# A change to a kernel

A Trainium2 kernel in Tile. Each change is traced through the code before it is run; then its result is given, and at the end why.

## The inputs

From the reference program:

~~~python
kernel_name = 'mk_gnn_preln_d4_gnn_r16_f88f90'
~~~

The reference program's inputs, by name, type and shape:

~~~text
x: float32 [6250, 128]
src: int32 [206250]
dst: int32 [206250]
edge_weight: float32 [206250]
L0_gnn_W1: float32 [128, 128]
L0_gnn_b1: float32 [128]
L0_gnn_W2: float32 [128, 128]
L0_gnn_b2: float32 [128]
L1_gnn_Wl: float32 [128, 128]
L1_gnn_bl: float32 [128]
L1_gnn_Wr: float32 [128, 128]
L1_gnn_gn_weight: float32 [128]
L1_gnn_gn_bias: float32 [128]
L1_gnn_mean_scale: float32 [128]
L2_gnn_x_clique: float32 [3125, 128]
L2_gnn_W: float32 [128, 128]
L2_gnn_b: float32 [128]
L3_gnn_W_in: float32 [128, 128]
L3_gnn_b_in: float32 [128]
L3_gnn_W_msg: float32 [128, 128]
L3_gnn_W_ih: float32 [384, 128]
L3_gnn_b_ih: float32 [384]
L3_gnn_W_hh: float32 [384, 128]
L3_gnn_b_hh: float32 [384]
L3_gnn_W_out: float32 [128, 128]
L3_gnn_b_out: float32 [128]
~~~

## The kernel

This version passes the check below. Parts that the changes do not touch are left out, as marked.

~~~python
from contextlib import ExitStack
from itertools import chain
import concourse.bass as bass
import concourse.tile as tile
from concourse import mybir
from concourse._compat import with_exitstack
from concourse.masks import make_identity
F32 = mybir.dt.float32
I32 = mybir.dt.int32
BF16 = mybir.dt.bfloat16
AF = mybir.ActivationFunctionType
ALU = mybir.AluOpType
DVE = mybir.EngineType.DVE
P = 128
D = 128
N = 6250
NB = -(-N // P)
NR = N - (NB - 1) * P
NPAD = NB * P
# ... lines 20 to 22 left out
NC = EC + 1
NQ = 3125
# ... lines 25 to 28 left out
GB = 4
GROUPS = [(g, min(GB, NB - g)) for g in range(0, NB, GB)]
EPS = 1e-5
@with_exitstack
def general(ctx: ExitStack, tc: tile.TileContext, a: dict, out: bass.AP):
    nc = tc.nc
    const = ctx.enter_context(tc.tile_pool(name="const", bufs=1))
    state = ctx.enter_context(tc.tile_pool(name="state", bufs=1))
    small = ctx.enter_context(tc.tile_pool(name="small", bufs=3))
    dram = ctx.enter_context(tc.tile_pool(name="dram", bufs=1, space=bass.MemoryType.DRAM))
    psum = ctx.enter_context(tc.tile_pool(name="psum", bufs=2, space=bass.MemoryType.PSUM))
# ... lines 40 to 47 left out
    before = const.tile([P, P], F32, name="before")
    nc.vector.tensor_scalar(before, iota_f, iota_p, None, op0=ALU.is_gt)
# ... lines 50 to 59 left out
    with tc.tile_pool(name="sort", bufs=1) as sort, tc.tile_pool(name="scan", bufs=2) as scan:
# ... lines 61 to 78 left out
        def place(key, pay, row, blocks):
# ... lines 80 to 86 left out
            for b in range(NB):
                m = scan.tile([P, NC], F32, name="mask")
                nc.vector.tensor_scalar(m, hi, float(b), None, op0=ALU.is_equal, op1=ALU.add,
                                        accum_out=count[:, b : b + 1])
            p_off = psum.tile([P, NB], F32, name="pA")
            nc.tensor.matmul(p_off, before, count, start=True, stop=True)
            first = small.tile([P, NB], F32, name="first")
# ... lines 94 to 102 left out
            p_base = psum.tile([P, NB], F32, name="pA")
# ... lines 104 to 112 left out
            iota_t = scan.tile([NB, NSTP], F32, name="run")
# ... lines 114 to 119 left out
                p_blk = psum.tile([1, 512], F32, name="pA")
# ... lines 121 to 124 left out
            slot = scan.tile([P, NC], F32, name="slot", bufs=1)
            nc.vector.memset(slot, 0.0)
            for b in range(NB):
                m = scan.tile([P, NC], F32, name="mask")
                nc.vector.tensor_scalar(m, hi, float(b), None, op0=ALU.is_equal)
                run = scan.tile([P, NC], F32, name="run")
# ... lines 131 to 139 left out
        def scatter(table, blank_dma, row, pay, edges, key):
            sync = mybir.DependencyInfo(mybir.DependencyClass.Sync, mybir.DependencyReason.DATA)
            dmas = []
            for c in range(NC):
# ... lines 144 to 149 left out
                tc.add_manual_dep(s.ins, blank_dma.ins.name, sync, reason="over the blank table")
                dmas.append(s)
            back = nc.sync.dma_start(edges, table.rearrange("(p t) k -> p t k", p=P))
            for s in dmas:
                tc.add_manual_dep(back.ins, s.ins.name, sync, reason="every row")
# ... lines 155 to 160 left out
    def weights(name, k=D, n=D):
        t = const.tile([k, n], F32, name=name)
        nc.scalar.dma_start(t, a[name])
        return t
    w1, w2, wl, wr, wc = (weights(n) for n in ("W1T", "W2T", "WlT", "WrT", "WcT"))
    w_in, w_msg, w_out = (weights(n) for n in ("W_inT", "W_msg", "W_outT"))
    w_ih, w_hh = weights("W_ihT", D, 3 * D), weights("W_hhT", D, 3 * D)
    b12, bl, b_out = weights("b12", 2), weights("bl", 1), weights("b_out", 1)
    b_in, b_ih, b_hh = weights("b_in", D, 1), weights("b_ih", D, 3), weights("b_hh", D, 3)
    b_rz = const.tile([P, 2], F32, name="b_rz")
    nc.vector.tensor_add(b_rz, b_ih[:, :2], b_hh[:, :2])
    def row_everywhere(name):
        t = const.tile([P, D], F32, name=name)
        nc.scalar.dma_start(t, a[name].to_broadcast([P, D]))
        return t
    mean_scale, gn_weight = row_everywhere("mean_scale"), row_everywhere("gn_weight")
    gn_bias, bc = row_everywhere("gn_bias"), row_everywhere("bc")
    b_res = const.tile([P, D], F32, name="b_res")
    nc.vector.tensor_add(b_res, gn_bias, bc)
    work = ctx.enter_context(tc.tile_pool(name="work", bufs=2))
    ring = ctx.enter_context(tc.tile_pool(name="ring", bufs=6))
    late = ctx.enter_context(tc.tile_pool(name="late", bufs=1))
    agg = late.tile([P, NPAD], F32, name="agg")
# ... lines 184 to 186 left out
    deg2 = late.tile([P, NB], F32, name="deg2")
    def rows(table, g, nb):
        return table[g * P : (g + nb) * P, :].rearrange("(b p) f -> p b f", p=P)
    def bcast(t, nb):
        return t[:, None, :].to_broadcast([P, nb, D])
    def flat(t):
        return t.rearrange("p b f -> p (b f)")
    def norm(g, nb, table):
        stats = small.tile([P, GB, 6], F32, name="stats")
        mv = small.tile([P, GB, 2], F32, name="mv")
        for j in range(nb):
            nc.vector.bn_stats(stats[:, j, :], x[:, g + j, :])
            nc.vector.bn_aggr(mv[:, j, :], stats[:, j, :])
        std = small.tile([P, GB], F32, name="std")
        nc.vector.tensor_scalar(std[:, :nb], mv[:, :nb, 1], EPS, None, op0=ALU.add)
        nc.scalar.activation(std[:, :nb], std[:, :nb], AF.Sqrt)
        rstd = small.tile([P, GB], F32, name="rstd")
        nc.vector.reciprocal(rstd[:, :nb], std[:, :nb])
        shift = small.tile([P, GB], F32, name="shift")
        nc.vector.scalar_tensor_tensor(shift[:, :nb], mv[:, :nb, 0], -1.0, rstd[:, :nb],
                                       op0=ALU.mult, op1=ALU.mult)
        for j in range(nb):
            nc.scalar.activation(h[:, g + j, :], x[:, g + j, :], AF.Relu,
                                 bias=shift[:, j : j + 1], scale=rstd[:, j : j + 1])
        if table is not None:
            nc.sync.dma_start(rows(table, g, nb), h[:, g : g + nb, :])
    def gather(tag, table, edges, blocks, acc, weighted, deg):
# ... lines 214 to 216 left out
        at = []
        for s in range(NST):
            if s % 4 == 0:
                _, at = nc.values_load_multi_w_load_instructions(
# ... lines 221 to 235 left out
            p = psum.tile([P, P + 1], F32, name="pS")
# ... lines 237 to 248 left out
        p = psum.tile([P, GB * P], F32, name="pT")
# ... lines 250 to 256 left out
    for g, nb in GROUPS:
# ... lines 258 to 266 left out
    for g, nb in GROUPS:
        norm(g, nb, node0)
    gather("0", node0, edges1, blocks1, agg, True, None)
    for g, nb in GROUPS:
        cols = slice(g * P, (g + nb) * P)
        w = nb * P
        pt = transposed(g, nb)
        inter = work.tile([P, GB * P], F32, name="wa")
        nc.vector.tensor_mul(inter[:, :w], agg[:, cols], pt[:, :w])
        po = psum.tile([P, GB * P], F32, name="pA")
# ... lines 277 to 281 left out
        full = work.tile([P, GB * P], F32, name="wb")
        nc.scalar.copy(full[:, :w], po[:, :w])
        leaky = work.tile([P, GB * P], F32, name="wc")
        nc.vector.scalar_tensor_tensor(leaky[:, :w], po[:, :w], 0.2, full[:, :w],
                                       op0=ALU.mult, op1=ALU.max)
        xg = flat(x[:, g : g + nb, :])
# ... lines 288 to 294 left out
    p_sum = psum.tile([P, D], F32, name="pS")
    for g, nb in GROUPS:
        w = nb * P
        pt = transposed(g, nb)
        ht = work.tile([P, GB * P], F32, name="wa")
        nc.scalar.copy(ht[:, :w], pt[:, :w])
        pa = psum.tile([P, GB * D], F32, name="pA")
        pb = psum.tile([P, GB * D], F32, name="pB")
        mean = work.tile([P, GB * D], F32, name="wb")
# ... lines 304 to 317 left out
    center = const.tile([P, D], F32, name="center")
    nc.vector.scalar_tensor_tensor(center, p_sum, 1.0 / N, mean_scale, op0=ALU.mult, op1=ALU.mult)
    p_sq = psum.tile([P, D], F32, name="pS")
    for g, nb in GROUPS:
        w = nb * P
        nc.vector.tensor_sub(f[:, g : g + nb, :], f[:, g : g + nb, :], bcast(center, nb))
        sq = work.tile([P, GB, D], F32, name="wb")
# ... lines 325 to 329 left out
    gain = const.tile([P, D], F32, name="gain")
# ... lines 331 to 334 left out
    hh = other
    for g, nb in GROUPS:
        cols = slice(g * P, (g + nb) * P)
        w = nb * P
        pa = psum.tile([P, GB * D], F32, name="pA")
        mean = work.tile([P, GB, D], F32, name="wb")
# ... lines 341 to 345 left out
        xg, hg, fg = (t[:, g : g + nb, :] for t in (x, h, f))
        nc.vector.tensor_mul(fg, fg, bcast(gain, nb))
        nc.gpsimd.tensor_tensor(hg, hg, bcast(b_res, nb), op=ALU.add)
# ... lines 349 to 353 left out
        ht = work.tile([P, GB * P], F32, name="wa")
# ... lines 355 to 358 left out
        pm = psum.tile([P, GB * D], F32, name="pA")
        for j in range(nb):
            nc.tensor.matmul(pm[:, j * D : (j + 1) * D], hh[:, (g + j) * P : (g + j + 1) * P],
                             w_msg, start=True, stop=True)
        msg = work.tile([P, GB, D], F32, name="wc")
# ... lines 364 to 366 left out
    for g, nb in GROUPS:
        cols = slice(g * P, (g + nb) * P)
        w = nb * P
        gates = []
        for i in range(2):
            pg = psum.tile([P, GB * P], F32, name="pA")
# ... lines 373 to 375 left out
            gate = work.tile([P, GB * P], F32, name=("wa", "wb")[i])
# ... lines 377 to 381 left out
        p_hn = psum.tile([P, GB * P], F32, name="pB")
# ... lines 383 to 386 left out
        new = work.tile([P, GB * P], F32, name="wc")
        nc.scalar.activation(new[:, :w], r[:, :w], AF.Tanh, bias=b_ih[:, 2:3])
        rest = hh[:, cols]
# ... lines 390 to 392 left out
        po = psum.tile([P, GB * D], F32, name="pT")
# ... lines 394 to 397 left out
        xg = flat(x[:, g : g + nb, :])
# ... lines 399 to 405 left out
WN = 2
H = P // WN
SB = 2
SW = SB * P
STRIPS = [(k, min(SB, NB - k * SB)) for k in range(-(-NB // SB))]
NS = len(STRIPS)
TW = 16
TI = 2
PW = 4
PT = 4
CB = 4
NQB = -(-NQ // P)
CHUNKS = [(g, min(CB, n - g)) for b, n in ((0, NQB), (NQB, NB)) for g in range(b, n, CB)]
NCH = len(CHUNKS)
CHUNK_OF = {g + j: (c, j) for c, (g, nb) in enumerate(CHUNKS) for j in range(nb)}
KB = 7
KQ = 5
# ... lines 423 to 425 left out
def fast(ctx: ExitStack, tc: tile.TileContext, a: dict, out: bass.AP, flag: bass.AP):
    nc = tc.nc
    const = ctx.enter_context(tc.tile_pool(name="f_const", bufs=1))
    dram = ctx.enter_context(tc.tile_pool(name="f_dram", bufs=1, space=bass.MemoryType.DRAM))
    small = ctx.enter_context(tc.tile_pool(name="f_small", bufs=3))
# ... lines 431 to 439 left out
    def weights(pool, name, k=D, n=D):
        t = pool.tile([k, n], F32, name="f_" + name)
        nc.scalar.dma_start(t, a[name])
        return t
    w1, w2, wr = (weights(const, n) for n in ("W1T", "W2T", "WrT"))
    def row_everywhere(pool, name, of):
        t = pool.tile([P, D], F32, name="f_" + name)
        nc.scalar.dma_start(t, of.to_broadcast([P, D]))
        return t
# ... lines 449 to 451 left out
    def bcast(t, nb):
        return t[:, None, :].to_broadcast([P, nb, D])
    cnt_d = dram.tile([NCH, P, CB, NB * P], BF16, name="cnt_d")
    cntT_d = dram.tile([P, NQB, NPAD], BF16, name="cntT_d")
    u_d = dram.tile([NPAD, D], F32, name="u_d")
    f_d = dram.tile([NPAD, D], F32, name="f_d")
    h_d = dram.tile([NPAD, D], F32, name="h_d")
    x_d = dram.tile([NPAD, D], F32, name="x_d")
    smp_d = dram.tile([NSMP, 1], I32, name="smp_d")
    deg_d = dram.tile([NS, P, WN], F32, name="deg_d")
    def rows(table, g, nb):
        return table[g * P : (g + nb) * P, :].rearrange("(b p) f -> p b f", p=P)
# ... lines 464 to 473 left out
    def norm(xs, hs, nb):
        stats = small.tile([P, CB, 6], F32, name="f_stats")
        mv = small.tile([P, CB, 2], F32, name="f_mv")
        for j in range(nb):
            nc.vector.bn_stats(stats[:, j, :], xs[:, j, :])
            nc.vector.bn_aggr(mv[:, j, :], stats[:, j, :])
        std = small.tile([P, CB], F32, name="f_std")
        nc.vector.tensor_scalar(std[:, :nb], mv[:, :nb, 1], EPS, None, op0=ALU.add)
        yield
        nc.scalar.activation(std[:, :nb], std[:, :nb], AF.Sqrt)
        yield
        rstd = small.tile([P, CB], F32, name="f_rstd")
        nc.vector.reciprocal(rstd[:, :nb], std[:, :nb])
        shift = small.tile([P, CB], F32, name="f_shift")
        nc.vector.scalar_tensor_tensor(shift[:, :nb], mv[:, :nb, 0], -1.0, rstd[:, :nb],
                                       op0=ALU.mult, op1=ALU.mult)
        yield
        for j in range(nb):
            nc.scalar.activation(hs[:, j, :], xs[:, j, :], AF.Relu,
                                 bias=shift[:, j : j + 1], scale=rstd[:, j : j + 1])
    def split(eng, parts, src, rest):
        eng.tensor_copy(parts[0], src)
        eng.tensor_tensor(rest, src, parts[0], op=ALU.subtract)
        eng.tensor_copy(parts[1], rest)
        eng.tensor_tensor(parts[2], rest, parts[1], op=ALU.subtract)
    def halves(eng, parts, src):
        eng.tensor_copy(parts[0], src)
        eng.tensor_tensor(parts[1], src, parts[0], op=ALU.subtract)
    with ExitStack() as bx:
        def pool(name, bufs):
            return bx.enter_context(tc.tile_pool(name="b_" + name, bufs=bufs))
        keep = pool("keep", 1)
        psum = bx.enter_context(tc.tile_pool(name="b_psum", bufs=1, space=bass.MemoryType.PSUM))
        smp = keep.tile([P, NSMP], mybir.dt.int16, name="smp")
        with tc.tile_pool(name="b_first", bufs=1) as first:
# ... lines 509 to 527 left out
        pay, hot, work = pool("pay", 2), pool("hot", 2), pool("work", 1)
        edge = pool("edge", 2)
        cnts, turned, once = pool("cnts", 2), pool("turned", 3), pool("once", 1)
# ... lines 531 to 534 left out
        def prepare(k):
# ... lines 536 to 539 left out
            at = small.tile([P, 1], F32, name="at")
# ... lines 541 to 544 left out
            line = once.tile([P, P], I32, name="line")
# ... lines 546 to 557 left out
            same = once.tile([P, P], BF16, name="same")
# ... lines 559 to 561 left out
            for h, half in halves_of:
# ... lines 563 to 566 left out
                node = small.tile([P, 1], F32, name="node")
# ... lines 568 to 571 left out
                yield
                here = deg[:, k, h : h + 1]
                nc.vector.tensor_scalar(same[:, half], dst[:, half], node, None, op0=ALU.is_equal,
                                        op1=ALU.add, accum_out=here)
# ... lines 576 to 579 left out
            yield
            nc.vector.tensor_scalar(same[:, half], dst[:, half], node, None, op0=ALU.is_equal,
                                    op1=ALU.add, accum_out=deg[:, k, WN - 1 : WN])
            for (h, half), node in zip(halves_of, nodes):
                nc.vector.tensor_scalar(other[:, half], dst[:, half], node, float(2 * P),
                                        op0=ALU.not_equal, op1=ALU.mult)
            sb = once.tile([P, P], I32, name="sb")
            nc.vector.tensor_scalar(sb, src, 7, None, op0=ALU.arith_shift_right)
            nc.vector.tensor_tensor(vals[:, 1, :], other, sb, op=ALU.add)
            sl = once.tile([P, P], I32, name="sl")
            nc.vector.tensor_scalar(sl, src, P - 1, None, op0=ALU.bitwise_and)
            nc.vector.tensor_copy(vals[:, 0, :], sl)
            rest = once.tile([P, P], F32, name="rest")
            split(nc.gpsimd, [vals[:, i, :] for i in (2, 3, 4)], wgt, rest)
            yield
# ... lines 595 to 598 left out
            parts = pay.tile([P, P // TI, 3, TI], BF16, name="by_edge")
            for t, i in ((keys, 0), (parts, 2)):
                to = pv[:, i : i + t.shape[2], :].rearrange("p i (q t) -> p q i t", t=TI)
                nc.scalar.copy(t, to)
            by_edge = keys, parts
            yield by_edge
        tq = TW // TI
        def one_hots(by_edge, t0):
            of = slice(t0 // TI, t0 // TI + tq)
            keys, parts = (t[:, of, :, None, :] for t in by_edge)
            def at(i, n):
                return keys[:, :, i].to_broadcast([P, tq, n, TI])
            def count_up(n):
                return iota[:, None, :n, :].to_broadcast([P, tq, n, TI])
# ... lines 613 to 616 left out
            nc.vector.tensor_tensor(k_hot[:, :, 1:], k_hot[:, :, :1].to_broadcast([P, tq, 3, NB, TI]),
                                    parts.to_broadcast([P, tq, 3, NB, TI]), op=ALU.mult)
            return s_hot, k_hot
        def count(w0, hots, cnt, edge_w):
            s_hot, k_hot = hots
            pk = psum.tile([P, WN, 512], F32, name="pK", bufs=3)
            for i in range(PW):
                (u, t), o = divmod(w0 % TW + i, TI), 2 * NB * i
                for j in (0, 2, 3):
                    for h in range(WN):
                        r = slice(h * H, (h + 1) * H)
                        if j:
                            to, rhs = slice(o + NB, o + 2 * NB), k_hot[r, u, j, :, t]
                        else:
                            to, rhs = slice(o, o + 2 * NB), k_hot[r, u, :2, :, t]
# ... lines 632 to 635 left out
            for i, m in enumerate((cnt[:, :, n0 % P : n0 % P + nn], edge_w[:, :, n0 : n0 + nn])):
                nc.scalar.copy(m.rearrange("p b (i h) -> p b i h", h=WN), by_block[:, i])
        def turn():
            kept = None
            for g in range(NQB):
                c, i = CHUNK_OF[g]
                for q in range(0, NB, 7):
                    tt = turned.tile([P, 7, P], BF16, name="tt")
                    nc.sync.dma_start_transpose(tt, cnt_d[c, :, i, q * P : (q + 7) * P])
                    if kept:
                        nc.sync.dma_start(*kept)
                    kept = cntT_d[:, g, q * P : (q + 7) * P], flat(tt)
                    yield
            nc.sync.dma_start(*kept)
        pieces = -(-SW // (WN * PW * PT))
        def layer0(k, nb, edge_w):
            g, w = k * SB, nb * P
            pl = psum.tile([P, SW], F32, name="pL")
            for i in range(pieces):
# ... lines 655 to 657 left out
                if i + 1 == pieces:
                    agg = work.tile([P, SW], F32, name="agg")
                    nc.scalar.copy(agg[:, :w], pl[:, :w])
                    ends.append(finish0(g, nb, agg))
                yield
        def finish0(g, nb, agg):
# ... lines 664 to 667 left out
            inter = work.tile([P, SW], F32, name="inter")
            nc.vector.tensor_mul(inter[:, :w], agg[:, :w], pt[:, :w])
            xs = work.tile([P, SB, D], F32, name="xs0")
            load_x(xs, g, nb)
            yield
            po = psum.tile([P, SW], F32, name="pD")
            for j in range(nb):
                s = slice(j * P, (j + 1) * P)
                nc.tensor.matmul(po[:, s], agg[:, s], w1, start=True, stop=False)
                nc.tensor.matmul(po[:, s], inter[:, s], w2, start=False, stop=True)
            full = work.tile([P, SW], F32, name="full")
            nc.vector.tensor_add(full[:, :w].rearrange("p (b f) -> p b f", f=D),
                                 po[:, :w].rearrange("p (b f) -> p b f", f=D), bcast(b12, nb))
            nc.vector.scalar_tensor_tensor(full[:, :w], full[:, :w], 0.2, full[:, :w],
                                           op0=ALU.mult, op1=ALU.max)
            nc.vector.tensor_add(flat(xs[:, :nb, :]), flat(xs[:, :nb, :]), full[:, :w])
            h1 = work.tile([P, SB, D], F32, name="h1")
            yield from norm(xs, h1, nb)
            nc.gpsimd.tensor_tensor(xs[:, :nb, :], xs[:, :nb, :], h1[:, :nb, :], op=ALU.add)
            nc.sync.dma_start(rows(u_d, g, nb), xs[:, :nb, :])
            nc.sync.dma_start(rows(h_d, g, nb), h1[:, :nb, :])
            yield
# ... lines 690 to 692 left out
            ht = work.tile([P, SW], F32, name="ht0")
            nc.scalar.copy(ht[:, :w], pt[:, :w])
            yield
            pf = psum.tile([P, SW], F32, name="pD")
            for j in range(nb):
                s = slice(j * P, (j + 1) * P)
                nc.tensor.matmul(pf[:, s], ht[:, s], wr, start=True, stop=True)
            fs = work.tile([P, SB, D], F32, name="fs")
            nc.vector.tensor_add(fs[:, :nb, :], pf[:, :w].rearrange("p (b f) -> p b f", f=D),
                                 bcast(bl, nb))
            nc.sync.dma_start(rows(f_d, g, nb), fs[:, :nb, :])
        for by_edge in prepare(0):
            pass
        before, ends, hots, turns = norms(), [], one_hots(by_edge, 0), turn()
        edges = prepare(1)
        next(edges)
        def strip(k, nb):
            nonlocal before, edges, by_edge, hots
            edge_w = edge.tile([P, NB, SW], F32, name="edge_w")
            end = ends.pop() if ends else iter(())
            last, piece, following = nb * P // WN, 0, None
            for w0 in range(0, last, PW):
                if w0 % TW == 0:
                    now, t1 = hots, w0 + TW
                    if t1 < last:
                        hots = one_hots(by_edge, t1)
                    elif following:
                        hots = one_hots(following, 0)
                if w0 * WN % P == 0:
                    cnt = cnts.tile([P, NB, P], BF16, name="cnt")
                count(w0, now, cnt, edge_w)
                g, w1 = k * SB + w0 * WN // P, w0 + PW
                if w1 * WN % P == 0:
                    c, i = CHUNK_OF[g]
                    nc.sync.dma_start(cnt_d[c, :, i, :], flat(cnt))
                if w1 % (PW * PT) and w1 < last:
                    continue
                if piece != 6:
                    next(end, None)
                if piece in (1, 3, 5):
                    next(edges, None)
                elif piece == 6:
                    following = next(edges, None)
                next(before, None)
                if piece == 7 and k + 2 < NS:
                    edges = prepare(k + 2)
                    next(edges)
                if k and piece < 8:
                    next(turns, None)
                piece += 1
            by_edge = following
            for _ in chain(before, end):
                pass
            before = layer0(k, nb, edge_w)
        strip(*STRIPS[0])
        with tc.manual_schedule():
            for k, nb in STRIPS[1:-1]:
                strip(k, nb)
        strip(*STRIPS[-1])
        end = ends.pop()
        for _ in before:
            next(end, None)
        for _ in chain(end, ends.pop(), turns):
            pass
        nc.sync.dma_start(deg_d.rearrange("s p w -> p s w"), deg)
        found = small.tile([P, 1], F32, name="found")
        nc.vector.tensor_reduce(found, deg, axis=mybir.AxisListType.XY, op=ALU.add)
        p_all = psum.tile([1, 1], F32, name="pL")
        nc.tensor.matmul(p_all, found, ones[:, :1], start=True, stop=True)
        nc.vector.tensor_copy(flag, p_all)
    late = ctx.enter_context(tc.tile_pool(name="f_late", bufs=1))
    ring = ctx.enter_context(tc.tile_pool(name="f_ring", bufs=3))
# ... lines 765 to 846 stand in the diff
            nc.gpsimd.tensor_tensor(total[:, :full, :], total[:, :full, :], blocks[:, :full, :], op=ALU.add)
        if full < nb:
            last = total[:NR, full, :]
            nc.gpsimd.tensor_tensor(last, last, blocks[:NR, full, :], op=ALU.add)
    def over_all(total):
        p = psum.tile([P, D], F32, name="pS")
# ... lines 853 to 921 stand in the diff
                                           inv2[:, g + j : g + j + 1], x[:, j, :],
                                           op0=ALU.mult, op1=ALU.add)
            nc.vector.scalar_tensor_tensor(x[:, j, :], last_out,
# ... lines 925 to 957 stand in the diff
            gate = work.tile([P, CB * P], F32, name=("wb", "wc")[i])
# ... lines 959 to 983 stand in the diff
            nc.sync.dma_start(rows(out, g, nb), x[:, :nb, :])
        else:
# ... lines 986 to 991 stand in the diff
        flag = keep.tile([1, 1], I32, name="flag")
        fast(tc, a, out, flag)
        found = nc.values_load(flag[0:1, 0:1], min_val=0, max_val=2 * E,
                               skip_runtime_bounds_check_because="a count of edges, each at most twice")
        with tc.If(found != E):
            general(tc, a, out)
def kernel(**inputs):
    import numpy as np
    import concourse.bacc as bacc
    from concourse.bass_utils import run_bass_kernel_spmd
    v = {k: np.asarray(t) for k, t in inputs.items()}
    arrays = {
        "x": v["x"],
        "src": v["src"],
        "dst": v["dst"],
        "edge_weight": v["edge_weight"],
        "W1T": v["L0_gnn_W1"].T,
        "W2T": v["L0_gnn_W2"].T,
        "b12": np.stack([v["L0_gnn_b1"], v["L0_gnn_b2"]]),
        "WlT": v["L1_gnn_Wl"].T,
        "WrT": v["L1_gnn_Wr"].T,
        "bl": v["L1_gnn_bl"][None, :],
        "gn_weight": v["L1_gnn_gn_weight"][None, :],
        "gn_bias": v["L1_gnn_gn_bias"][None, :],
        "mean_scale": v["L1_gnn_mean_scale"][None, :],
        "x_clique": v["L2_gnn_x_clique"],
        "WcT": v["L2_gnn_W"].T,
        "bc": v["L2_gnn_b"][None, :],
        "W_inT": v["L3_gnn_W_in"].T,
        "b_in": v["L3_gnn_b_in"][:, None],
        "W_msg": v["L3_gnn_W_msg"],
        "W_ihT": v["L3_gnn_W_ih"].T,
        "b_ih": v["L3_gnn_b_ih"].reshape(3, D).T,
        "W_hhT": v["L3_gnn_W_hh"].T,
        "b_hh": v["L3_gnn_b_hh"].reshape(3, D).T,
        "W_outT": v["L3_gnn_W_out"].T,
        "b_out": v["L3_gnn_b_out"][None, :],
    }
    arrays = {f"in_{k}": np.ascontiguousarray(t) for k, t in arrays.items()}
    nc = bacc.Bacc("TRN2", target_bir_lowering=False, num_devices=1)
    aps = {
        k[3:]: nc.dram_tensor(k, t.shape, mybir.dt.from_np(t.dtype), kind="ExternalInput").ap()
        for k, t in arrays.items()
    }
    out = nc.dram_tensor("out", (N, D), F32, kind="ExternalOutput").ap()
    with tile.TileContext(nc) as tc:
# ... lines 1038 to 1040 left out
~~~

## The check

Each version is built for the chip and then run in the instruction-level simulator with its race detector on. The run must end, and the outputs must be finite and agree with the reference within bounds. A version can fail by a data race, a semaphore race, a deadlock, NaN or inf, wrong values, a read of memory that it has not written, or a refusal by the build. The simulator fills memory that was never written with NaN and refuses most reads of bytes that still belong to an earlier tile. Tile gives a tile its slot at its first write; tiles of one tag take their slots in the order in which the code first writes them, while other ready work may be reordered; a deadlock over slots is found when the kernel is built. The race detector takes semaphore waits and drains, with what follows from them, as order. Queue order serves between TensorE's matmuls and transposes, except in the row-tile case below; on another engine it does not order a compute instruction's write after an earlier compute instruction's read, whatever the distance. It also counts as data races, when nothing orders them, two engines on one PSUM bank and 32-partition quadrant, reads included; two matmuls from different row tiles of one tiling mode into one bank and quadrant; and two Pool instructions in which different Q7 cores both read or both write the same 16 partitions, the cores being counted from each operand's start partition. A wait on an engine's compute instruction covers its earlier compute instructions. Most reads of SBUF or PSUM bytes last written under another tensor's name are refused, padding included.

## Change 1, to the kernel above

~~~diff
--- before.py
+++ after.py
@@ -765,82 +765,64 @@
     wide = ctx.enter_context(tc.tile_pool(name="f_wide", bufs=2))
     work = ctx.enter_context(tc.tile_pool(name="f_work", bufs=2))
     psum = ctx.enter_context(tc.tile_pool(name="f_psum", bufs=1, space=bass.MemoryType.PSUM))
-    def dense(parts, by_node, seen=None):
+    def dense(parts, by_node, seen=None, ahead=None):
         last, step, dve = (NB, KB, 4) if by_node else (NQB, KQ, 3)
-        for c, (g, nb) in enumerate(CHUNKS):
-            w = nb * P
-            acc = psum.tile([P, CB * P], F32, name="acc", bufs=2)
-            for q in range(0, last, step):
-                if by_node:
-                    t = ring.tile([P, CB, KB, P], BF16, name="ring")
-                    nc.sync.dma_start(t[:, :nb].rearrange("p b k n -> p b (k n)"),
-                                      cnt_d[c, :, :nb, q * P : (q + KB) * P])
-                    t = t[:, :nb].rearrange("p b k n -> p k b n")
+        def bring(c, g, nb, q):
+            if ahead and c == 0:
+                ahead(q + step)
+            if by_node:
+                t = ring.tile([P, CB, KB, P], BF16, name="ring")
+                nc.sync.dma_start(t[:, :nb].rearrange("p b k n -> p b (k n)"),
+                                  cnt_d[c, :, :nb, q * P : (q + KB) * P])
+                t = t[:, :nb].rearrange("p b k n -> p k b n")
+            else:
+                t = ring.tile([P, KQ, CB, P], BF16, name="ring")
+                nc.sync.dma_start(t[:, :, :nb].rearrange("p k b n -> p k (b n)"),
+                                  cntT_d[:, q : q + KQ, g * P : (g + nb) * P])
+                t = t[:, :, :nb]
+            some = wide.tile([P, 4, CB, P], F32R, name="some")
+            others = wide.tile([P, 3, CB, P], F32R, name="others")
+            if seen is None:
+                nc.vector.tensor_copy(some[:, :dve, :nb], t[:, :dve])
+                nc.scalar.copy(others[:, : step - dve, :nb], t[:, dve:])
+            rhs = [some[:, i, :nb] if i < dve else others[:, i - dve, :nb] for i in range(step)]
+            for i in range(step if seen is not None else 0):
+                total = seen[:, c, q + i : q + i + 1]
+                if i < dve:
+                    nc.vector.tensor_scalar(rhs[i], t[:, i], 1.0, None, op0=ALU.mult,
+                                            op1=ALU.add, accum_out=total)
                 else:
-                    t = ring.tile([P, KQ, CB, P], BF16, name="ring")
-                    nc.sync.dma_start(t[:, :, :nb].rearrange("p k b n -> p k (b n)"),
-                                      cntT_d[:, q : q + KQ, g * P : g * P + w])
-                    t = t[:, :, :nb]
-                some = wide.tile([P, 4, CB, P], F32R, name="some")
-                others = wide.tile([P, 3, CB, P], F32R, name="others")
-                if seen is None:
-                    nc.vector.tensor_copy(some[:, :dve, :nb], t[:, :dve])
-                    nc.scalar.copy(others[:, : step - dve, :nb], t[:, dve:])
-                for i in range(step):
-                    rhs = some[:, i, :nb] if i < dve else others[:, i - dve, :nb]
-                    if seen is not None:
-                        total = seen[:, c, q + i : q + i + 1]
-                        if i < dve:
-                            nc.vector.tensor_scalar(rhs, t[:, i], 1.0, None, op0=ALU.mult,
-                                                    op1=ALU.add, accum_out=total)
-                        else:
-                            nc.scalar.activation(rhs, t[:, i], AF.Copy, accum_out=total)
-                    for j in range(2):
-                        nc.tensor.matmul(acc[:, :w], parts[:, q + i, j, :], rhs,
-                                         start=q + i + j == 0, stop=q + i + j == last)
-            yield g, nb, acc
-    h_parts = late.tile([P, NB, 2, D], F32R, name="parts")
-    fh = late.tile([P, NPAD], F32, name="fh")
-    f = fh.rearrange("p (b f) -> p b f", f=D)
-    for i, (g, nb) in enumerate(GROUPS):
-        nc.sync.dma_start(f[:, g : g + nb, :], rows(h_d, g, nb))
-        halves(nc.vector, [h_parts[:, g : g + nb, i, :] for i in range(2)], f[:, g : g + nb, :])
-    deg2 = late.tile([P, NCH, NB], F32, name="deg2")
-    layer1 = dense(h_parts, True, deg2)
-    first = next(layer1)
-    for g, nb in GROUPS:
-        nc.sync.dma_start(f[:, g : g + nb, :], rows(f_d, g, nb))
-    wl, wc, w_in = (weights(late, n) for n in ("WlT", "WcT", "W_inT"))
-    w_msg, w_out = (weights(late, n) for n in ("W_msg", "W_outT"))
-    w_ih, w_hh = weights(late, "W_ihT", D, 3 * D), weights(late, "W_hhT", D, 3 * D)
-    b_in = weights(late, "b_in", D, 1)
-    b_ih, b_hh = weights(late, "b_ih", D, 3), weights(late, "b_hh", D, 3)
-    b_rz = late.tile([P, 2], F32, name="f_b_rz")
-    nc.vector.tensor_add(b_rz, b_ih[:, :2], b_hh[:, :2])
-    mean_scale, gn_weight, gn_bias, bc, b_out = (
-        row_everywhere(late, n, a[n]) for n in ("mean_scale", "gn_weight", "gn_bias", "bc", "b_out"))
-    b_res = late.tile([P, D], F32, name="f_b_res")
-    nc.vector.tensor_add(b_res, gn_bias, bc)
-    inv1 = late.tile([P, NS * SB], F32, name="inv1")
-    with nc.allow_non_contiguous_dma(reason="one number for each node, once"):
-        nc.sync.dma_start(inv1, deg_d.rearrange("s p w -> (s p w)").rearrange("(b p) -> p b", p=P))
-    nc.vector.tensor_scalar(inv1, inv1, 1.0, None, op0=ALU.max)
-    nc.vector.reciprocal(inv1, inv1)
-    q_parts = late.tile([P, NQB, 2, D], F32R, name="q_parts")
-    for g in range(0, NQB, GB):
-        nb = min(GB, NQB - g)
-        xq = work.tile([P, GB, D], F32, name="xq")
-        n = min(NQ - g * P, nb * P)
-        if n < nb * P:
-            nc.sync.dma_start(xq[:, nb - 1, :], a["x_clique"][NQ - 1 :, :].to_broadcast([P, D]))
-        if n >= P:
-            nc.sync.dma_start(xq[:, : n // P, :], rows(a["x_clique"], g, n // P))
-        if n % P:
-            nc.sync.dma_start(xq[: n % P, nb - 1, :], a["x_clique"][NQ - n % P :, :])
-        halves(nc.gpsimd, [q_parts[:, g : g + nb, i, :] for i in range(2)], xq[:, :nb, :])
-    last_row = late.tile([P, 1], F32, name="last_row")
-    with nc.allow_non_contiguous_dma(reason="one row, once"):
-        nc.sync.dma_start(last_row, a["x_clique"][NQ - 1 :, :].rearrange("o f -> f o"))
+                    nc.scalar.activation(rhs[i], t[:, i], AF.Copy, accum_out=total)
+            return rhs
+        steps = [(c, g, nb, q) for c, (g, nb) in enumerate(CHUNKS) for q in range(0, last, step)]
+        ready = bring(*steps[0])
+        yield
+        for n, (c, g, nb, q) in enumerate(steps):
+            now = ready
+            if n + 1 < len(steps):
+                ready = bring(*steps[n + 1])
+            if q == 0:
+                acc = psum.tile([P, CB * P], F32, name="acc", bufs=2)
+            for i in range(step):
+                for j in range(2):
+                    nc.tensor.matmul(acc[:, : nb * P], parts[:, q + i, j, :], now[i],
+                                     start=q + i + j == 0, stop=q + i + j == last)
+            yield (g, nb, acc) if q + step == last else None
+    running, waiting = [], []
+    def between(free=True):
+        running[:] = [work for work in running if next(work, work) is not work]
+        if free and waiting and len(running) < 3:
+            running.append(waiting.pop(0))
+    def run(layer, end, chores=()):
+        chores = iter(chores)
+        for done in layer:
+            between()
+            for chore in next(chores, ()):
+                chore()
+            if done:
+                work = end(*done)
+                next(work)
+                waiting.append(work)
     def over_nodes(total, blocks, g, nb):
         full = nb if g + nb < NB else nb - 1
         if full:
@@ -853,69 +835,127 @@
         for j in range(CB):
             nc.tensor.matmul(p, ones, total[:, j, :], start=j == 0, stop=j == CB - 1)
         return p
+    h_parts = late.tile([P, NB, 2, D], F32R, name="parts")
+    fh = late.tile([P, NPAD], F32, name="fh")
+    f = fh.rearrange("p (b f) -> p b f", f=D)
+    to_split = list(GROUPS)
+    def h_up_to(q):
+        while to_split and to_split[0][0] < q:
+            g, nb = to_split.pop(0)
+            nc.sync.dma_start(f[:, g : g + nb, :], rows(h_d, g, nb))
+            halves(nc.vector, [h_parts[:, g : g + nb, i, :] for i in range(2)], f[:, g : g + nb, :])
+    deg2 = late.tile([P, NCH, NB], F32, name="deg2")
+    inv1 = late.tile([P, NS * SB], F32, name="inv1")
+    wl, wc, w_in, w_msg, w_out = (late.tile([P, D], F32, name="f_" + n)
+                                  for n in ("WlT", "WcT", "W_inT", "W_msg", "W_outT"))
+    w_ih, w_hh = (late.tile([P, 3 * D], F32, name="f_" + n) for n in ("W_ihT", "W_hhT"))
+    b_in = late.tile([P, 1], F32, name="f_b_in")
+    b_ih, b_hh = (late.tile([P, 3], F32, name="f_" + n) for n in ("b_ih", "b_hh"))
+    b_rz = late.tile([P, 2], F32, name="f_b_rz")
+    mean_scale, gn_weight, gn_bias, bc, b_out = (
+        late.tile([P, D], F32, name="f_" + n) for n in ("mean_scale", "gn_weight", "gn_bias", "bc", "b_out"))
+    b_res = late.tile([P, D], F32, name="f_b_res")
+    def load(t, n):
+        return lambda: nc.sync.dma_start(t, a[n])
+    def load_row(t, n):
+        return lambda: nc.sync.dma_start(t, a[n].to_broadcast([P, D]))
+    def inverse_degrees():
+        with nc.allow_non_contiguous_dma(reason="one number for each node, once"):
+            nc.sync.dma_start(inv1, deg_d.rearrange("s p w -> (s p w)").rearrange("(b p) -> p b", p=P))
+        nc.vector.tensor_scalar(inv1, inv1, 1.0, None, op0=ALU.max)
+        nc.vector.reciprocal(inv1, inv1)
+    def load_f(g, nb):
+        return lambda: nc.sync.dma_start(f[:, g : g + nb, :], rows(f_d, g, nb))
+    q_parts = late.tile([P, NQB, 2, D], F32R, name="q_parts")
+    def load_q(g):
+        def go():
+            nb = min(GB, NQB - g)
+            xq = work.tile([P, GB, D], F32, name="xq", bufs=1)
+            n = min(NQ - g * P, nb * P)
+            if n < nb * P:
+                nc.sync.dma_start(xq[:, nb - 1, :], a["x_clique"][NQ - 1 :, :].to_broadcast([P, D]))
+            if n >= P:
+                nc.sync.dma_start(xq[:, : n // P, :], rows(a["x_clique"], g, n // P))
+            if n % P:
+                nc.sync.dma_start(xq[: n % P, nb - 1, :], a["x_clique"][NQ - n % P :, :])
+            halves(nc.gpsimd, [q_parts[:, g : g + nb, i, :] for i in range(2)], xq[:, :nb, :])
+        return go
+    last_row = late.tile([P, 1], F32, name="last_row")
+    def load_last():
+        with nc.allow_non_contiguous_dma(reason="one row, once"):
+            nc.sync.dma_start(last_row, a["x_clique"][NQ - 1 :, :].rearrange("o f -> f o"))
     f_sum = late.tile([P, CB, D], F32, name="f_sum")
-    nc.gpsimd.memset(f_sum, 0.0)
-    for g, nb, acc in chain((first,), layer1):
-        w = nb * P
-        agg = work.tile([P, CB * P], F32, name="wa")
+    sq_sum = late.tile([P, CB, D], F32, name="sq_sum")
+    center, gain, last_out = (late.tile([P, D], F32, name=n) for n in ("center", "gain", "last_out"))
+    inv2, to_last = (late.tile([P, NB], F32, name=n) for n in ("inv2", "to_last"))
+    last_rows = late.tile([P, P], F32, name="last_rows")
+    def copied(acc, w):
+        agg = work.tile([P, CB * P], F32, name="wa", bufs=5)
         nc.scalar.copy(agg[:, :w], acc[:, :w])
+        return agg
+    def times(agg, weight, nb):
         pa = psum.tile([P, CB * D], F32, name="pA")
         for j in range(nb):
             s = slice(j * D, (j + 1) * D)
-            nc.tensor.matmul(pa[:, s], agg[:, s], wl, start=True, stop=True)
+            nc.tensor.matmul(pa[:, s], agg[:, s], weight, start=True, stop=True)
+        return pa
+    def end1(g, nb, acc):
+        agg = copied(acc, nb * P)
+        yield
+        pa = times(agg, wl, nb)
         for j in range(nb):
             nc.vector.scalar_tensor_tensor(f[:, g + j, :], pa[:, j * D : (j + 1) * D],
                                            inv1[:, g + j : g + j + 1], f[:, g + j, :],
                                            op0=ALU.mult, op1=ALU.add)
+        yield
         fg = flat(f[:, g : g + nb, :])
         nc.scalar.activation(fg, fg, AF.Gelu)
         over_nodes(f_sum, f[:, g : g + nb, :], g, nb)
-    p_sum = over_all(f_sum)
-    center = late.tile([P, D], F32, name="center")
-    nc.vector.scalar_tensor_tensor(center, p_sum, 1.0 / N, mean_scale, op0=ALU.mult, op1=ALU.mult)
-    last_rows = late.tile([P, P], F32, name="last_rows")
-    nc.vector.tensor_copy(last_rows, last_row.to_broadcast([P, P]))
-    p_last = psum.tile([P, D], F32, name="pS")
-    nc.tensor.matmul(p_last, last_rows, wc, start=True, stop=True)
-    last_out = late.tile([P, D], F32, name="last_out")
-    nc.scalar.copy(last_out, p_last)
-    inv2 = late.tile([P, NB], F32, name="inv2")
-    by_source = deg2.rearrange("p d s -> p s d")
-    nc.vector.tensor_reduce(inv2, by_source, axis=mybir.AxisListType.X, op=ALU.add)
-    nc.vector.tensor_scalar(inv2, inv2, 1.0, None, op0=ALU.max)
-    nc.vector.reciprocal(inv2, inv2)
-    to_last = late.tile([P, NB], F32, name="to_last")
-    nc.vector.tensor_reduce(to_last, by_source[:, :, -(-NQB // CB) :], axis=mybir.AxisListType.X, op=ALU.add)
-    nc.vector.tensor_mul(to_last, to_last, inv2)
-    sq_sum = late.tile([P, CB, D], F32, name="f_sum")
-    nc.gpsimd.memset(sq_sum, 0.0)
-    for g, nb in GROUPS:
-        nc.vector.tensor_sub(f[:, g : g + nb, :], f[:, g : g + nb, :], bcast(center, nb))
-        sq = work.tile([P, GB, D], F32, name="wb")
-        nc.scalar.activation(sq[:, :nb, :], f[:, g : g + nb, :], AF.Square)
-        over_nodes(sq_sum, sq, g, nb)
-    p_sq = over_all(sq_sum)
-    gain = late.tile([P, D], F32, name="gain")
-    nc.vector.tensor_scalar(gain, p_sq, 1.0 / N, EPS, op0=ALU.mult, op1=ALU.add)
-    nc.scalar.activation(gain, gain, AF.Sqrt)
-    nc.vector.reciprocal(gain, gain)
-    nc.vector.tensor_mul(gain, gain, gn_weight)
-    m_parts = late.tile([P, NB, 2, D], F32R, name="parts")
+    def graph_norm():
+        yield
+        yield
+        p_sum = over_all(f_sum)
+        nc.vector.scalar_tensor_tensor(center, p_sum, 1.0 / N, mean_scale, op0=ALU.mult, op1=ALU.mult)
+        yield
+        nc.vector.tensor_copy(last_rows, last_row.to_broadcast([P, P]))
+        p_last = psum.tile([P, D], F32, name="pS")
+        nc.tensor.matmul(p_last, last_rows, wc, start=True, stop=True)
+        nc.scalar.copy(last_out, p_last)
+        for i, (g, nb) in enumerate(GROUPS):
+            nc.vector.tensor_sub(f[:, g : g + nb, :], f[:, g : g + nb, :], bcast(center, nb))
+            sq = work.tile([P, GB, D], F32, name="wb")
+            nc.scalar.activation(sq[:, :nb, :], f[:, g : g + nb, :], AF.Square)
+            over_nodes(sq_sum, sq, g, nb)
+            if i % 2:
+                yield
+        by_source = deg2.rearrange("p d s -> p s d")
+        nc.vector.tensor_reduce(inv2, by_source, axis=mybir.AxisListType.X, op=ALU.add)
+        nc.vector.tensor_scalar(inv2, inv2, 1.0, None, op0=ALU.max)
+        nc.vector.reciprocal(inv2, inv2)
+        nc.vector.tensor_reduce(to_last, by_source[:, :, -(-NQB // CB) :], axis=mybir.AxisListType.X, op=ALU.add)
+        nc.vector.tensor_mul(to_last, to_last, inv2)
+        yield
+        yield
+        p_sq = over_all(sq_sum)
+        nc.vector.tensor_scalar(gain, p_sq, 1.0 / N, EPS, op0=ALU.mult, op1=ALU.add)
+        nc.scalar.activation(gain, gain, AF.Sqrt)
+        yield
+        nc.vector.reciprocal(gain, gain)
+        nc.vector.tensor_mul(gain, gain, gn_weight)
+    m_parts = h_parts
     hh = fh
-    for g, nb, acc in dense(q_parts, False):
+    def end2(g, nb, acc):
         w = nb * P
         cols = slice(g * P, g * P + w)
-        agg = work.tile([P, CB * P], F32, name="wa")
-        nc.scalar.copy(agg[:, :w], acc[:, :w])
-        pa = psum.tile([P, CB * D], F32, name="pA")
-        for j in range(nb):
-            s = slice(j * D, (j + 1) * D)
-            nc.tensor.matmul(pa[:, s], agg[:, s], wc, start=True, stop=True)
+        agg = copied(acc, w)
+        yield
+        pa = times(agg, wc, nb)
         x = work.tile([P, CB, D], F32, name="x")
         xg, fg = x[:, :nb, :], f[:, g : g + nb, :]
         nc.sync.dma_start(xg, rows(u_d, g, nb))
         nc.gpsimd.tensor_tensor(xg, xg, bcast(b_res, nb), op=ALU.add)
         nc.vector.tensor_mul(fg, fg, bcast(gain, nb))
+        yield
         nc.vector.tensor_add(xg, xg, fg)
         for j in range(nb):
             nc.vector.scalar_tensor_tensor(x[:, j, :], pa[:, j * D : (j + 1) * D],
@@ -925,33 +965,42 @@
                                            to_last[:, g + j : g + j + 1], x[:, j, :],
                                            op0=ALU.mult, op1=ALU.add)
         h = work.tile([P, CB, D], F32, name="wb")
-        for _ in norm(xg, h, nb):
+        steps = norm(xg, h, nb)
+        next(steps)
+        yield
+        next(steps)
+        yield
+        for _ in steps:
             pass
         nc.gpsimd.tensor_tensor(xg, xg, bcast(b_out, nb), op=ALU.add)
         nc.sync.dma_start(rows(x_d, g, nb), xg)
+        yield
         pt = psum.tile([P, CB * P], F32, name="pT")
         for j in range(nb):
             nc.tensor.transpose(pt[:, j * P : (j + 1) * P], h[:, j, :], ident)
         ht = work.tile([P, CB * P], F32, name="wc")
         nc.scalar.copy(ht[:, :w], pt[:, :w])
+        yield
         ph = psum.tile([P, CB * P], F32, name="pB")
         nc.tensor.matmul(ph[:, :w], w_in, ht[:, :w], start=True, stop=True)
         nc.scalar.activation(hh[:, cols], ph[:, :w], AF.Identity, bias=b_in)
-        pm = psum.tile([P, CB * D], F32, name="pT")
+        yield
+        pm = psum.tile([P, CB * D], F32, name="pM")
         for j in range(nb):
             nc.tensor.matmul(pm[:, j * D : (j + 1) * D], hh[:, (g + j) * P : (g + j + 1) * P],
                              w_msg, start=True, stop=True)
         msg = work.tile([P, CB, D], F32, name="wd")
         nc.scalar.copy(flat(msg[:, :nb, :]), pm[:, :w])
+        yield
         halves(nc.vector, [m_parts[:, g : g + nb, i, :] for i in range(2)], msg[:, :nb, :])
-    for g, nb, acc in dense(m_parts, True):
+    def end3(g, nb, acc):
         w = nb * P
         cols = slice(g * P, g * P + w)
-        agg = work.tile([P, CB * P], F32, name="wa")
-        nc.scalar.copy(agg[:, :w], acc[:, :w])
-        gates = []
+        agg = copied(acc, w)
+        yield
+        gates, r_z = [], ("pA", "pM")
         for i in range(2):
-            pg = psum.tile([P, CB * P], F32, name="pA")
+            pg = psum.tile([P, CB * P], F32, name=r_z[i])
             s = slice(i * D, (i + 1) * D)
             nc.tensor.matmul(pg[:, :w], w_ih[:, s], agg[:, :w], start=True, stop=False)
             nc.tensor.matmul(pg[:, :w], w_hh[:, s], hh[:, cols], start=False, stop=True)
@@ -959,25 +1008,29 @@
             nc.scalar.activation(gate[:, :w], pg[:, :w], AF.Sigmoid, bias=b_rz[:, i : i + 1])
             gates.append(gate)
         r, z = gates
+        yield
+        p_hn = psum.tile([P, CB * P], F32, name="pT")
+        nc.tensor.matmul(p_hn[:, :w], w_hh[:, 2 * D :], hh[:, cols], start=True, stop=True)
         p_in = psum.tile([P, CB * P], F32, name="pB")
         nc.tensor.matmul(p_in[:, :w], w_ih[:, 2 * D :], agg[:, :w], start=True, stop=True)
-        p_hn = psum.tile([P, CB * P], F32, name="pT")
-        nc.tensor.matmul(p_hn[:, :w], w_hh[:, 2 * D :], hh[:, cols], start=True, stop=True)
         nc.vector.scalar_tensor_tensor(r[:, :w], p_hn[:, :w], b_hh[:, 2:3], r[:, :w],
                                        op0=ALU.add, op1=ALU.mult)
         nc.vector.tensor_add(r[:, :w], r[:, :w], p_in[:, :w])
+        yield
         new = work.tile([P, CB * P], F32, name="wd")
         nc.scalar.activation(new[:, :w], r[:, :w], AF.Tanh, bias=b_ih[:, 2:3])
+        x = work.tile([P, CB, D], F32, name="x")
+        nc.sync.dma_start(x[:, :nb, :], rows(x_d, g, nb))
+        yield
         keep_h = hh[:, cols]
         nc.vector.tensor_sub(keep_h, keep_h, new[:, :w])
         nc.vector.tensor_mul(keep_h, keep_h, z[:, :w])
         nc.vector.tensor_add(new[:, :w], new[:, :w], keep_h)
+        yield
         po = psum.tile([P, CB * D], F32, name="pA")
         for j in range(nb):
             o = po[:, j * D : (j + 1) * D]
             nc.tensor.matmul(o, new[:, j * P : (j + 1) * P], w_out, start=True, stop=True)
-        x = work.tile([P, CB, D], F32, name="x")
-        nc.sync.dma_start(x[:, :nb, :], rows(x_d, g, nb))
         xg = flat(x[:, :nb, :])
         nc.vector.tensor_add(xg, xg, po[:, :w])
         if g + nb < NB:
@@ -986,6 +1039,45 @@
             if nb > 1:
                 nc.sync.dma_start(rows(out, g, nb - 1), x[:, : nb - 1, :])
             nc.sync.dma_start(out[(NB - 1) * P :, :], x[:NR, nb - 1, :])
+    with tc.manual_schedule():
+        n1 = NB // KB
+        chores = [[] for _ in range(NCH * n1)]
+        chores[0] += [load(wl, "WlT"), lambda: nc.gpsimd.memset(f_sum, 0.0)]
+        chores[1] += [inverse_degrees, lambda: nc.gpsimd.memset(sq_sum, 0.0)]
+        for c, (g, nb) in enumerate(CHUNKS):
+            chores[c * n1 + (5 if c == 0 else 2)].append(load_f(g, nb))
+        for i, g in enumerate(range(0, NQB, GB)):
+            chores[(i + 2) * n1 + 4].append(load_q(g))
+        for i, (t, n) in enumerate(((wc, "WcT"), (w_in, "W_inT"), (w_msg, "W_msg"), (w_out, "W_outT"),
+                                    (w_ih, "W_ihT"), (w_hh, "W_hhT"), (b_in, "b_in"), (b_ih, "b_ih"),
+                                    (b_hh, "b_hh"))):
+            chores[(i + 2) * n1].append(load(t, n))
+        for i, (t, n) in enumerate(((mean_scale, "mean_scale"), (gn_weight, "gn_weight"),
+                                    (gn_bias, "gn_bias"), (bc, "bc"), (b_out, "b_out"))):
+            chores[(i + 2) * n1 + 6].append(load_row(t, n))
+        chores[8 * n1 + 5].append(load_last)
+        chores[11 * n1].append(lambda: nc.vector.tensor_add(b_rz, b_ih[:, :2], b_hh[:, :2]))
+        chores[11 * n1 + 2].append(lambda: nc.vector.tensor_add(b_res, gn_bias, bc))
+        run(dense(h_parts, True, deg2, h_up_to), end1, chores)
+        running.extend(waiting)
+        running.append(graph_norm())
+        waiting.clear()
+        layer2 = dense(q_parts, False)
+        next(layer2)
+        normed = running[-1]
+        for done in layer2:
+            between(normed not in running)
+            if done:
+                work_2 = end2(*done)
+                next(work_2)
+                waiting.append(work_2)
+        layer3 = dense(m_parts, True)
+        next(layer3)
+        while waiting or len(running) > 2:
+            between()
+        run(layer3, end3)
+        while running or waiting:
+            between()
 def gnn_kernel(tc: tile.TileContext, a: dict, out: bass.AP):
     nc = tc.nc
     with tc.tile_pool(name="flag", bufs=1) as keep:
~~~

### Trace

1. Hunks in order.
 - Hunk 1: `dense` becomes a one-step-ahead generator. `bring` touches `ring` (3 slots), `some` and `others` (2 each), and `acc` (2 banks). `between` and `run` drive the coroutines. The up-front h, f, weight and q loads go.
 - Hunk 2: `h_up_to`, load closures, `wa` with `bufs=5`, `xq` with `bufs=1`, and separate `f_sum` and `sq_sum`. `m_parts = h_parts` replaces a second tile of tag `parts`. `end1`, `graph_norm` and `end2` become generators, and tag `pM` is new.
 - Hunks 3 and 4: `end2` and `end3` are cut into stages; `p_hn` and the `x` load move.
 - Hunk 5: everything is driven inside `tc.manual_schedule()`, with `chores`.

2. Constants: NB=49, NQB=25. CHUNKS has 7 entries over 0..24 (the last is (24,1)) and 6 over 25..48 (the last is (45,4)), so NCH=13. Layer 1 has 13*7=91 steps. The highest chore index is 12*7+2=86, within 91. PSUM: acc 2, pA, pS, pT, pB, pM = 7 banks of 8, each tile at most 2 KiB.

3. SBUF space, per partition: parts 50176, fh 25088, q_parts 25600, wide 28672, ring 21504, wa 10240, wb/wc/wd/x 16384, xq 2048, and about 18000 for the other `late` tiles. That is about 197.7 KB of about 208 KiB. The printed `f_const` weights add 1536 and the `f_small` tiles are small. The rest of `f_const` is left out. Nothing printed crosses the limit.

4. Does `load_f` overwrite h before it is split? `ahead(q + step)` runs for c=0. At q=0 it splits groups 0 and 4; at q=42 it splits 44 and 48, during n=5. `chores[5]` loads f for blocks 0..3, after those were split at the first bring. Chunk 1 loads at chore 9, after every split. h_parts blocks 0..6 are written before matmul n=0. Closed by `while to_split and to_split[0][0] < q`.

5. Do `some` and `others` stand two deep? `bring(n+1)` takes the slot of n-1, whose matmuls were issued in the preceding trip. With two slots this is satisfiable. `acc` of chunk c is copied by `next(work)` as soon as it is done, so two banks serve.

6. Layer 1 endings: chunk 0 is done at trip 7 (`copied`), appended at 8, stepped at 9 and 10. `wl`, `inv1`, f and the memsets are all earlier chores. Chunk 11 is finished by trip 87, so at the end only chunk 12 waits. `running` becomes [end1 of chunk 12, graph_norm].

7. `graph_norm` in layer 2, where m counts `between` calls. m=1: end1 does its matmul stage and graph_norm reaches yield 1. m=2: end1 adds to `f_sum` and finishes; graph_norm reaches yield 2. m=3: `over_all(f_sum)`, after the sum. m=4..9: groups in pairs. m=10: group 12 and `inv2`. m=11: an empty stage. m=12: `over_all(sq_sum)`. m=13: reciprocal, and it ends. The argument `normed not in running` is evaluated before the call, so it is first true at m=14. No read comes before its write.

8. Layer 2 chunks take 5 steps, so workers w0, w1, w2 are created after m=5, 10, 15. At most three `wa` tiles are held, so `bufs=5` serves. Releases into `running`:
 - m=14: w0 appended.
 - m=15: w0 stage 1; w1 appended; then w2 is created.
 - m=16: w0 stage 2, w1 stage 1; `len(running) < 3` holds with 2, so w2 is appended.
 - m=17: w0 stage 3, w1 stage 2, w2 stage 1.

9. How many `x` tiles are live at m=17? Stage 1 holds `x = work.tile([P, CB, D], F32, name="x")` and `nc.sync.dma_start(xg, rows(u_d, g, nb))`, the first write. The last accesses are in stage 4: the Relu reads in `for _ in steps`, then `nc.gpsimd.tensor_tensor(xg, xg, bcast(b_out, nb), op=ALU.add)` and `nc.sync.dma_start(rows(x_d, g, nb), xg)`. w0 holds its x from m=15 to m=18, w1 from 16 to 19, and w2 wants one at 17. Pool `f_work` has `bufs=2`, and this tag has no override. The third tile needs w0's slot, which is free only after w0's stage 4.

10. Can w0's stage 4 pass the waiting load? The block is under `tc.manual_schedule()`, taken here as keeping the written order. On SP, w2's load into x stands before w0's store to `x_d`, and the load waits for that store. Pool has the same knot: w2's `tensor_tensor` with `b_res` waits for its load and stands before w0's `tensor_tensor` with `b_out`, which the store needs. The Trainium skill's PSUM page calls the Pool queue strict FIFO, so nothing on it moves past. This is a cycle over a slot.

11. Is it confined to x? `h` of tag `wb` is first written at stage 4 by the Relu and last read by the transposes of stage 5: w0 at 18..19, w1 at 19..20, w2 at 20..21. Two live at most. `wc` is written and read over stages 5 and 6, `wd` over 7 and 8. The small tiles have three slots for at most three norms. The x tag alone overflows.

12. PSUM single-bank tags in layer 2: `pA` is written in stage 1 and read in stage 2. At m=16 w0's stage 2 runs before w1's stage 1, because the list steps the oldest first. `pT`, `pB` and `pM` are written and read within a stage. Later workers come every 5 calls: w3 is appended at 22, and x holds two at most from there. The cycle belongs to the burst after graph_norm.

13. Start of layer 3: are all of `m_parts` written? w11 is created at m=60 and appended at 61, and does stage 4 at m=65. w12 is created at m=65. `while waiting or len(running) > 2` runs once: w11 stage 5, w12 appended, length 2, exit. Then `run(layer3, end3)`: n=0 matmuls, call 1 (w12 stage 1), and so on to n=5, call 6 (w12 stage 6).

14. The n=6 matmuls read `parts[:, 42..48]`. w12's `halves(nc.vector, [m_parts[:, g : g + nb, i, :] ...` is stage 8, reached at call 8, after n=7. So blocks 45..48 still hold h_parts when chunk 0 uses them. They are initialised and under the same name since `m_parts = h_parts`, so Tile orders the later write behind the read, and no race or NaN follows. Nodes 0..511 would take h1 instead of messages from the last 490 sources: wrong, finite values. w11's blocks 41..44 are written at call 3, before n=5, and close.

15. `end3`: `agg` lives to stage 2. Stage 1 uses pA and pM, stage 2 uses pT and pB, stage 6 uses pA. Workers arrive every 7 calls with 6 stages, so they hardly overlap. `x` reads `x_d`, stored by the matching end2 earlier. This closes.

16. Weighing: two faults stand. The x tag needs three slots of two at m=17, in written order, on SP and Pool alike; the build meets it before any value exists. The stale `m_parts` blocks would give wrong values if the build got past. The one thing not printed is how strictly `manual_schedule` holds the order; if it let w0's stage 4 move ahead, the second fault would show. The forecast is a deadlock over the `x` slots.

Verdict before the run: it deadlocks (chance of passing: 4 in 100).

### Result

The version deadlocked.

~~~text
DeadlockException: Deadlock detected!
Tile x_30627 (needed by I-30628, InstDMACopy from kernel.py::955) is waiting for a slot of tag 'x' (without tag= or offset=, a tile's tag is its name) of pool 'f_work' (bufs=2); all of that tag's slots are held by x_30529, x_30579.
If the tiles on a line above must be live at the same time, raise bufs= for their tag or give some of them another tag.
  line 1129, in kernel: with tile.TileContext(nc) as tc:
~~~

## Trying a fix

Steps 9 and 10 found it: x_30627, wanted by DMA I-30628, is w2's `x`, the third of the burst, while x_30529 and x_30579, held by w0 and w1, fill `bufs=2` of `f_work`. Three slots keep the three-worker overlap. Step 14's stale `m_parts` fault stands too, so the drain must go further.

~~~diff
--- before.py
+++ after.py
@@ -951,5 +951,5 @@
         yield
         pa = times(agg, wc, nb)
-        x = work.tile([P, CB, D], F32, name="x")
+        x = work.tile([P, CB, D], F32, name="x", bufs=3)
         xg, fg = x[:, :nb, :], f[:, g : g + nb, :]
         nc.sync.dma_start(xg, rows(u_d, g, nb))
@@ -1020,5 +1020,5 @@
         new = work.tile([P, CB * P], F32, name="wd")
         nc.scalar.activation(new[:, :w], r[:, :w], AF.Tanh, bias=b_ih[:, 2:3])
-        x = work.tile([P, CB, D], F32, name="x")
+        x = work.tile([P, CB, D], F32, name="x", bufs=3)
         nc.sync.dma_start(x[:, :nb, :], rows(x_d, g, nb))
         yield
@@ -1074,5 +1074,5 @@
         layer3 = dense(m_parts, True)
         next(layer3)
-        while waiting or len(running) > 2:
+        while waiting or len(running) > 1:
             between()
         run(layer3, end3)
~~~

With `len(running) < 3`, three `x` slots cover the burst. They add 2048 bytes to about 197.7 KB of about 208 KiB, so space likely holds despite the left-out tiles. The longer drain calls `between` four times: w11 ends and w12 finishes stage 3. Its stage 8 then falls in layer 3's fifth call, before the n=6 matmuls read blocks 45 to 48. Other tags need at most their slots. The remaining risk is an ordering fault in left-out lines. Chance of passing: 84 in 100.

The patched version passed the check.

The pass confirms the `x` and drain edits together, not on a chip. The patch cures the slot cycle and keeps three workers; it gives up 2048 bytes per partition. By the code, the drain edit cures the stale `m_parts` blocks, at the price of three more `between` calls before layer 3's matmuls. No run tested that hunk alone. Another place to mend is `len(running) < 3`: a limit of two would hold `x` to two tiles.

## Why change 1 failed

The rule comes from the message: a tag may have no more live tiles than `bufs`, counted from first write to last access. A further tile waits for a slot, and that wait is a deadlock only where the access that would free a slot is ordered behind it. Before the change each loop body ended with its `x` before the next began, so two slots served.

The burst needs `between(normed not in running)`, which starts no worker until `graph_norm` ends. Three finished chunks then enter on successive calls. `tc.manual_schedule()` evidently keeps the written order, so the store that would free a slot cannot move ahead.

The drain edit addresses a different fault, which the failing run never reached. Its rule: since `m_parts = h_parts`, a read issued before the new write takes the old values. Tile orders the later write behind it, so no race is reported, and only the comparison with the reference could show the fault.

On a chip. The build stops while the instructions are being ordered, so no program exists and nothing reaches a chip.

The trace in hindsight. The forecast was right. Step 9 decided it, with step 10 supplying the wait cycle. Step 10 rested on an assumption about `manual_schedule`, which the deadlock supports.

Step 15 is false in "Stage 6 uses pA" and "with 6 stages": counting as the trace does, `end3` has five stages after creation, and `po` is in stage 5. Its conclusion is unaffected. Step 1 is false in two details that nothing later rests on: `bring` does not touch `acc`, which the main loop of `dense` takes under `if q == 0:`, and tag `pM` first appears in hunk 3, not hunk 2.

The second fault, in steps 13 and 14, is real by the code, but no run showed it alone. In the patched version w12 writes blocks 45..48 at layer 3's fifth call, which follows n=4, so the n=6 matmuls read messages.

To carry over. When straight-line loop bodies become staggered coroutines in written order, count for each pool tag the workers between first write and last read, especially in the burst after a held-back queue is released, and compare that with `bufs`. Also check that a producer's last stage is issued before the next layer's first read of its blocks.
